# A change to a kernel

A Trainium2 kernel in Tile. Each change is traced through the code before it is run; then its result is given, and at the end why.

## The inputs

From the reference program:

~~~python
kernel_name = 'mk_prb_d1_jaxref_r2_d10c29'
_drawn_inputs = setup_inputs
def setup_inputs(seed: int=0):
    np.random.seed(seed)
    _w = jnp.asarray
    def _L0_attn_setup():
        import jax, jax.numpy as jnp
        import numpy as np
        B, S, D, H = (4, 1024, 512, 16)
        HD = D // H
        key = jax.random.key(seed)
        ks = jax.random.split(key, 5)
        s = 1.0 / np.sqrt(D)
        return {'x': jax.random.normal(ks[0], (B, S, D), dtype=jnp.float32), 'W_attn': jax.random.normal(ks[1], (D, 3 * D), dtype=jnp.float32) * s, 'b_attn': jnp.zeros((3 * D,), dtype=jnp.float32), 'W_proj': jax.random.normal(ks[2], (D, D), dtype=jnp.float32) * s, 'b_proj': jnp.zeros((D,), dtype=jnp.float32)}
    _L0_attn_in = _L0_attn_setup()
    def _L0_ffn_setup():
        import jax, jax.numpy as jnp
        import numpy as np
        BLOCK = 16
        _GRID = jnp.array([0.0, 0.5, 1.0, 1.5, 2.0, 3.0, 4.0, 6.0], dtype=jnp.float32)
        _MID = jnp.array([0.25, 0.75, 1.25, 1.75, 2.5, 3.5, 5.0], dtype=jnp.float32)
        def fp4_quant_dequant(x):
            shape = x.shape
            xb = x.reshape(shape[:-1] + (shape[-1] // BLOCK, BLOCK))
            scale = jnp.max(jnp.abs(xb), axis=-1, keepdims=True) / 6.0
            scale = jnp.maximum(scale, jnp.float32(1e-12))
            xn = xb / scale
            idx = jnp.searchsorted(_MID, jnp.abs(xn))
            q = _GRID[idx] * jnp.sign(xn) * scale
            return q.reshape(shape)
        def fp4_linear(x, w):
            xq = fp4_quant_dequant(x)
            wq = fp4_quant_dequant(w)
            return jnp.einsum('bsk,nk->bsn', xq, wq)
        key = jax.random.key(seed)
        k1, k2, k3, k4 = jax.random.split(key, 4)
        H, I = (512, 1408)
        x = jax.random.normal(k1, (4, 2048, H), dtype=jnp.float32)
        w_gate = jax.random.normal(k2, (I, H), dtype=jnp.float32) * 0.02
        w_up = jax.random.normal(k3, (I, H), dtype=jnp.float32) * 0.02
        w_down = jax.random.normal(k4, (H, I), dtype=jnp.float32) * 0.02
        return {'x': x, 'w_gate': w_gate, 'w_up': w_up, 'w_down': w_down}
    _L0_ffn_in = _L0_ffn_setup()
    _d = {'L0_attn_x': _L0_attn_in['x'], 'L0_attn_W_attn': _L0_attn_in['W_attn'], 'L0_attn_b_attn': _L0_attn_in['b_attn'], 'L0_attn_W_proj': _L0_attn_in['W_proj'], 'L0_attn_b_proj': _L0_attn_in['b_proj'], 'L0_ffn_w_gate': _L0_ffn_in['w_gate'], 'L0_ffn_w_up': _L0_ffn_in['w_up'], 'L0_ffn_w_down': _L0_ffn_in['w_down']}
    _x0 = _d['L0_attn_x']
    _d['L0_attn_x'] = jax.random.normal(jax.random.fold_in(jax.random.key(seed), 1), (8, 1024, 512), dtype=_x0.dtype)
    del _x0
    return _d
def setup_inputs(seed=0):
    import zlib
    import numpy as np
    out = dict(_drawn_inputs(seed))
    spreads = {'L0_attn_b_attn': (0.0, 0.1), 'L0_attn_b_proj': (0.0, 0.1)}
    factors = {}
    for name, (base, spread) in spreads.items():
        noise = np.random.default_rng([zlib.crc32(name.encode()), seed]).standard_normal(out[name].shape)
        drawn = base * np.exp(spread * noise) if base else spread * noise
        out[name] = jnp.asarray(drawn.astype(out[name].dtype))
    for name, factor in factors.items():
        out[name] = (out[name] * factor).astype(out[name].dtype)
    return out
~~~

## The kernel

This version passes the check below.

~~~python
from contextlib import ExitStack
import concourse.bass as bass
import concourse.tile as tile
from concourse import mybir
from concourse.masks import make_causal_mask, make_identity
from concourse._compat import with_exitstack
F32 = mybir.dt.float32
F32R = mybir.dt.float32r
BF16 = mybir.dt.bfloat16
I32 = mybir.dt.int32
AF = mybir.ActivationFunctionType
ALU = mybir.AluOpType
AX = mybir.AxisListType
PSUM = bass.MemoryType.PSUM
DRAM = bass.MemoryType.DRAM
P = 128
HEADS = 16
BLOCK = 16
EPS = 1e-5
MASKED = -1e30
@with_exitstack
def kernel_body(
    ctx: ExitStack,
    tc: tile.TileContext,
    x: bass.AP,
    w_attn: bass.AP,
    b_attn: bass.AP,
    w_proj: bass.AP,
    b_proj: bass.AP,
    w_gate: bass.AP,
    w_up: bass.AP,
    w_down: bass.AP,
    out: bass.AP,
):
    nc = tc.nc
    B, S, D = x.shape
    I = w_gate.shape[0]
    HD = D // HEADS
    NC = D // P
    NI = I // P
    NT = S // P
    QT = 2
    QW = QT * P
    HPC = P // HD
    QG = 4
    W = QG * P
    SCALE = HD**-0.5
    CW = 4 * P
    chunks = [(c, min(CW, I - c)) for c in range(0, I, CW)]
    const = ctx.enter_context(tc.tile_pool(name="const", bufs=1))
    p1 = ctx.enter_context(tc.tile_pool(name="p1", bufs=1))
    p2 = ctx.enter_context(tc.tile_pool(name="p2", bufs=2))
    p3 = ctx.enter_context(tc.tile_pool(name="p3", bufs=3))
    p4 = ctx.enter_context(tc.tile_pool(name="p4", bufs=4))
    dram = ctx.enter_context(tc.tile_pool(name="dram", bufs=2, space=DRAM))
    ps_s = ctx.enter_context(tc.tile_pool(name="ps_s", bufs=2, space=PSUM))
    ps_w = ctx.enter_context(tc.tile_pool(name="ps_w", bufs=2, space=PSUM))
    ps_g = ctx.enter_context(tc.tile_pool(name="ps_g", bufs=2, space=PSUM))
    ps_a = ctx.enter_context(tc.tile_pool(name="ps_a", bufs=1, space=PSUM))
    ident = const.tile([P, P], F32, name="ident")
    make_identity(nc, ident)
    mask = const.tile([P, P], F32, name="mask")
    make_causal_mask(nc, mask, mask_val=MASKED)
    power = const.tile([P, 1], F32, name="power")
    nc.gpsimd.memset(power, -0.5)
    ones_f = const.tile([P, P], F32, name="ones_f")
    nc.gpsimd.memset(ones_f, 1.0)
    ones = const.tile([P, P], F32R, name="ones")
    nc.vector.tensor_copy(ones, ones_f)
    shifts = []
    for k in range(2):
        sh = const.tile([P, QG, P], F32, name=f"shift{k}")
        nc.gpsimd.memset(sh, 0.0)
        shifts.append(sh)
    wp = const.tile([P, NC, D], F32, name="wp")
    bqk = const.tile([P, 2, NC], F32, name="bqk")
    bv = const.tile([P, NC], F32, name="bv")
    bp = const.tile([P, D], F32, name="bp")
    wgT = const.tile([P, NC, I], F32, name="wgT")
    wuT = const.tile([P, NC, I], F32, name="wuT")
    wdT = const.tile([P, NI, D], F32, name="wdT")
    def load_attention_weights():
        nc.sync.dma_start(out=bqk, in_=b_attn[0 : 2 * D].rearrange("(s c p) -> p s c", p=P, c=NC))
        nc.vector.tensor_scalar_mul(bqk[:, 0, :], bqk[:, 0, :], SCALE)
        nc.sync.dma_start(out=bv, in_=b_attn[2 * D : 3 * D].rearrange("(c p) -> p c", p=P))
        nc.sync.dma_start(out=bp, in_=b_proj.partition_broadcast(P))
        nc.sync.dma_start(out=wp, in_=w_proj.rearrange("(c p) f -> p c f", p=P))
    def quantised(src, w):
        nb = w // BLOCK
        blocks = lambda a: a.rearrange("p (n e) -> p n e", e=BLOCK)
        spread = lambda a: a.unsqueeze(2).broadcast_to([P, nb, BLOCK])
        scale = p4.tile([P, CW // BLOCK], F32, name="scale")[:, :nb]
        inv = p4.tile([P, CW // BLOCK], F32, name="inv")[:, :nb]
        nc.vector.tensor_reduce(scale, blocks(src), AX.X, ALU.max, apply_absolute_value=True)
        nc.vector.tensor_scalar(scale, scale, 1.0 / 6.0, 1e-12, ALU.mult, ALU.max)
        nc.vector.reciprocal(inv, scale)
        nc.vector.tensor_scalar_mul(inv, inv, 1.0 - 2.0**-24)
        xs = p2.tile([P, CW], F32, name="xs")[:, :w]
        step = p2.tile([P, CW], F32, name="step")[:, :w]
        nc.vector.tensor_tensor(blocks(xs), blocks(src), spread(inv), ALU.mult)
        nc.vector.tensor_scalar(
            step.bitcast(I32), xs.bitcast(I32), 0x7F800000, None, ALU.bitwise_and
        )
        nc.vector.tensor_scalar(step, step, 1.0, 1.5 * 2.0**22, ALU.max, ALU.mult)
        nc.vector.tensor_tensor(xs, xs, step, ALU.add)
        nc.vector.tensor_tensor(xs, xs, step, ALU.subtract)
        nc.vector.tensor_tensor(blocks(xs), blocks(xs), spread(scale), ALU.mult)
        return xs
    def transposed(dst, src, n, engine):
        pt = ps_g.tile([P, 512], F32, name="g")
        for i in range(n):
            nc.tensor.transpose(pt[:, i * P : (i + 1) * P], src[:, i * P : (i + 1) * P], ident)
        engine(dst, pt[:, : n * P].rearrange("p (n e) -> p n e", e=P))
    def quantise_weight(src, dst):
        rows, cols = src.shape
        for r in range(rows // P):
            for c in range(0, cols, CW):
                w = min(CW, cols - c)
                raw = p2.tile([P, CW], F32, name="hid")[:, :w]
                nc.sync.dma_start(out=raw, in_=src[r * P : (r + 1) * P, c : c + w])
                wq = quantised(raw, w)
                transposed(
                    dst[:, c // P : (c + w) // P, r * P : (r + 1) * P], wq, w // P, nc.scalar.copy
                )
    def prepare(b, t, xnT):
        i = t % QT
        xt = p2.tile([P, D], F32, name="xt")
        nc.sync.dma_start(out=xt, in_=x[b, t * P : (t + 1) * P, :])
        stats = p4.tile([P, 6], F32, name="stats")
        mv = p4.tile([P, 2], F32, name="mv")
        rstd = p4.tile([P, 1], F32, name="rstd")
        nc.vector.bn_stats(stats, xt)
        nc.vector.bn_aggr(mv, stats)
        nc.vector.tensor_scalar_add(rstd, mv[:, 1:2], EPS)
        nc.gpsimd.tensor_tensor(rstd, rstd, power, ALU.pow)
        xn = xt
        nc.vector.tensor_scalar(xn, xt, mv[:, 0:1], rstd, ALU.subtract, ALU.mult)
        transposed(xnT[:, :, i * P : (i + 1) * P], xn, NC, nc.scalar.copy)
        xq = quantised(xn, D)
        xqT = p1.tile([P, NC, P], F32, name="xqT")
        transposed(xqT, xq, NC, nc.scalar.copy)
        kept = dram.tile([P, NC, P], F32, name="xq_kept", bufs=NT + 4)
        nc.sync.dma_start(out=kept, in_=xqT)
        return kept
    def project(g, xnT, qk_kept, v_kept):
        wa_in = w_attn.rearrange("(c p) f -> p c f", p=P)
        def weights(col):
            wa = p2.tile([P, NC, 2 * P], F32, name="wa")
            nc.sync.dma_start(out=wa, in_=wa_in[:, :, col : col + 2 * P])
            return wa
        for s in range(2):
            for f in range(0, NC, 2):
                wa = weights(s * D + f * P)
                pq = ps_g.tile([P, 2, QW], F32, name="g")
                for j in range(2):
                    for c in range(NC):
                        nc.tensor.matmul(
                            pq[:, j, :],
                            lhsT=wa[:, c, j * P : (j + 1) * P],
                            rhs=xnT[:, c, :],
                            start=(c == 0),
                            stop=(c == NC - 1),
                        )
                full = p1.tile([P, 2, QW], F32, name="full")
                for j in range(2):
                    nc.scalar.activation(
                        full[:, j, :],
                        pq[:, j, :],
                        AF.Identity,
                        bias=bqk[:, s, f + j : f + j + 1],
                        scale=SCALE if s == 0 else 1.0,
                    )
                high = p2.tile([P, 2, QW], F32R, name="high")
                low = p2.tile([P, 2, QW], F32R, name="low")
                nc.vector.tensor_copy(high, full)
                nc.vector.tensor_tensor(low, full, high.bitcast(F32), ALU.subtract)
                for piece, part in ((0, high), (1, low)):
                    nc.sync.dma_start(
                        out=qk_kept[s, piece, f : f + 2, :, g * QW : (g + 1) * QW].rearrange("f p t -> p f t"),
                        in_=part.bitcast(F32),
                    )
        for f in range(0, NC, 2):
            wa = weights(2 * D + f * P)
            pv = ps_g.tile([P, QT, 2 * P], F32, name="g")
            for i in range(QT):
                for c in range(NC):
                    nc.tensor.matmul(
                        pv[:, i, :],
                        lhsT=xnT[:, c, i * P : (i + 1) * P],
                        rhs=wa[:, c, :],
                        start=(c == 0),
                        stop=(c == NC - 1),
                    )
            v = p1.tile([P, QT, 2 * P], F32, name="v")
            nc.scalar.copy(v, pv)
            nc.sync.dma_start(
                out=v_kept[g * QT : (g + 1) * QT, :, f * P : (f + 2) * P].rearrange("t p c -> p t c"), in_=v
            )
    def stack(pool, name, kept, pieces, f, t0):
        tl = pool.tile([P, HPC, W], F32R, name=name)
        for g, piece in enumerate(pieces):
            nc.sync.dma_start(
                out=tl.bitcast(F32)[g * HD : (g + 1) * HD],
                in_=kept[piece, f, :, t0 : t0 + W].rearrange("(r d) t -> d r t", d=HD),
            )
        return tl
    def attend(f, Q, qk_kept, v_kept, y_kept, ks, vs, sh):
        t0 = Q * W
        if Q == 0:
            ks.clear(), vs.clear()
        qs = stack(p2, "qs", qk_kept[0], (0, 0, 1, 1), f, t0)
        ks.append(stack(p3, "ks", qk_kept[1], (0, 1, 0, 1), f, t0))
        v = p3.tile([P, QG, P], F32, name="vs")
        nc.sync.dma_start(
            out=v, in_=v_kept[Q * QG : (Q + 1) * QG, :, f * P : (f + 1) * P].rearrange("t p c -> p t c")
        )
        vs.append(v)
        NH = QG * HPC
        top = p2.tile([P, 2, NH], F32, name="top")
        total = p2.tile([P, 2, NH], F32, name="total")
        for i in range(QG):
            for r in range(HPC):
                k = i * HPC + r
                for h in range(Q + 1):
                    n = W if h < Q else (i + 1) * P
                    sc = ps_s.tile([P, W], F32, name="s")
                    nc.tensor.matmul(
                        sc[:, :n],
                        lhsT=qs[:, r, i * P : (i + 1) * P],
                        rhs=ks[h][:, r, :n],
                        start=True,
                        stop=True,
                    )
                    if h == Q:
                        nc.vector.tensor_tensor(sc[:, n - P : n], sc[:, n - P : n], mask, ALU.add)
                    nc.vector.tensor_reduce(top[:, h, k : k + 1], sc[:, :n], AX.X, ALU.max, negate=True)
                    junk = p1.tile([P, W], BF16, name="junk")
                    nc.scalar.activation(
                        junk[:, :n],
                        sc[:, :n],
                        AF.Exp,
                        bias=top[:, h, k : k + 1],
                        accum_out=total[:, h, k : k + 1],
                    )
        neg = p2.tile([P, NH], F32, name="neg")
        if Q == 0:
            sums, tops = total[:, 0, :], top[:, 0, :]
        else:
            tops = p2.tile([P, NH], F32, name="tops")
            nc.vector.tensor_tensor(tops, top[:, 0, :], top[:, 1, :], ALU.min)
            less = p2.tile([P, 2, NH], F32, name="less")
            for h in range(2):
                nc.vector.tensor_tensor(less[:, h, :], tops, top[:, h, :], ALU.subtract)
            nc.scalar.activation(less, less, AF.Exp)
            nc.vector.tensor_tensor(less, less, total, ALU.mult)
            sums = p2.tile([P, NH], F32, name="sums")
            nc.vector.tensor_tensor(sums, less[:, 0, :], less[:, 1, :], ALU.add)
        logs = p2.tile([P, NH], F32, name="logs")
        nc.scalar.activation(logs, sums, AF.Ln)
        nc.vector.tensor_tensor(neg, tops, logs, ALU.subtract)
        high = p2.tile([P, NH], F32R, name="neg_high")
        nc.vector.tensor_copy(high, neg)
        sh4 = sh.rearrange("p i (r e) -> p i r e", e=HD)
        as4 = lambda a: a.rearrange("p (i r) -> p i r", r=HPC)
        nc.vector.tensor_copy(sh4[:, :, :, 0], as4(high.bitcast(F32)))
        nc.vector.tensor_tensor(sh4[:, :, :, 1], as4(neg), as4(high.bitcast(F32)), ALU.subtract)
        pt = ps_g.tile([P, W], F32, name="g")
        for i in range(QG):
            nc.tensor.transpose(pt[:, i * P : (i + 1) * P], sh[:, i, :], ident)
        shT = p2.tile([P, W], F32R, name="shT")
        nc.scalar.copy(shT, pt)
        y = ps_a.tile([P, W], F32, name="y")
        last = (Q + 1) * QG - 1
        for r0 in range(0, HPC, 2):
            for j in range(last + 1):
                h, jj = j // QG, j % QG
                q0 = jj * P if h == Q else 0
                pair = []
                for r in (r0, r0 + 1):
                    w = ps_w.tile([P, W], F32, name="w")
                    nc.tensor.matmul(
                        w[:, q0:],
                        lhsT=ones[r * HD : (r + 1) * HD, :],
                        rhs=shT[r * HD : (r + 1) * HD, q0:],
                        start=True,
                        stop=False,
                    )
                    pair.append(w)
                weights = []
                for r, w in zip((r0, r0 + 1), pair):
                    nc.tensor.matmul(
                        w[:, q0:],
                        lhsT=ks[h][:, r, jj * P : (jj + 1) * P],
                        rhs=qs[:, r, q0:],
                        start=False,
                        stop=True,
                    )
                    pr = p4.tile([P, W], F32, name="pr")
                    nc.scalar.activation(pr[:, q0:], w[:, q0:], AF.Exp)
                    if h == Q:
                        nc.gpsimd.affine_select(
                            out=pr[:, q0 : q0 + P],
                            in_=pr[:, q0 : q0 + P],
                            compare_op=ALU.is_ge,
                            fill=0.0,
                            base=0,
                            pattern=[[1, P]],
                            channel_multiplier=-1,
                        )
                    weights.append(pr)
                for r, pr in zip((r0, r0 + 1), weights):
                    nc.tensor.matmul(
                        y[r * HD : (r + 1) * HD, q0:],
                        lhsT=vs[h][:, jj, r * HD : (r + 1) * HD],
                        rhs=pr[:, q0:],
                        start=(j == 0),
                        stop=(j == last),
                        skip_group_check=True,
                    )
        ys = p1.tile([P, W], F32, name="ys")
        nc.scalar.activation(ys, y, AF.Identity, bias=bv[:, f : f + 1])
        nc.sync.dma_start(out=y_kept[f, :, t0 : t0 + W], in_=ys)
    def feed_forward(b, t, xq_kept):
        xqT = p3.tile([P, NC, P], F32, name="back")
        nc.sync.dma_start(out=xqT, in_=xq_kept)
        xr = p3.tile([P, D], F32, name="res")
        nc.sync.dma_start(out=xr, in_=x[b, t * P : (t + 1) * P, :])
        nc.gpsimd.tensor_tensor(xr, xr, bp, ALU.add)
        acc = ps_a.tile([P, D], F32, name="acc")
        for i0, w in chunks:
            gu = []
            for wT in (wgT, wuT):
                pg = ps_g.tile([P, CW], F32, name="g")
                for c in range(NC):
                    nc.tensor.matmul(
                        pg[:, :w],
                        lhsT=xqT[:, c, :],
                        rhs=wT[:, c, i0 : i0 + w],
                        start=(c == 0),
                        stop=(c == NC - 1),
                    )
                gu.append(pg)
            hid = p2.tile([P, CW], F32, name="hid")[:, :w]
            nc.scalar.activation(hid, gu[0][:, :w], AF.Silu)
            nc.vector.tensor_tensor(hid, hid, gu[1][:, :w], ALU.mult)
            hq = quantised(hid, w)
            hqT = p2.tile([P, CW // P, P], F32, name="hqT")
            transposed(hqT[:, : w // P, :], hq, w // P, nc.scalar.copy)
            for j in range(w // P):
                i = i0 // P + j
                nc.tensor.matmul(
                    acc, lhsT=hqT[:, j, :], rhs=wdT[:, i, :], start=(i == 0), stop=(i == NI - 1)
                )
        nc.vector.tensor_tensor(xr, acc, xr, ALU.add)
        kept = dram.tile([P, D], F32, name="part_kept", bufs=NT + 4)
        nc.sync.dma_start(out=kept, in_=xr)
        return kept
    def finish(b, t, y_kept, part_kept):
        yT = p3.tile([P, NC, P], F32, name="back")
        nc.sync.dma_start(out=yT, in_=y_kept[:, :, t * P : (t + 1) * P].rearrange("f p t -> p f t"))
        part = p3.tile([P, D], F32, name="res")
        nc.sync.dma_start(out=part, in_=part_kept)
        po = ps_g.tile([P, D], F32, name="g")
        for c in range(NC):
            nc.tensor.matmul(po, lhsT=yT[:, c, :], rhs=wp[:, c, :], start=(c == 0), stop=(c == NC - 1))
        nc.vector.tensor_tensor(part, po, part, ALU.add)
        nc.sync.dma_start(out=out[b, t * P : (t + 1) * P, :], in_=part)
    def kept_of_batch():
        qk = dram.tile([2, 2, NC, P, S], F32, name="qk_kept")
        v = dram.tile([NT, P, D], F32, name="v_kept")
        return qk, v, []
    def prepare_step(b, t, kept, xnTs):
        if t % QT == 0:
            xnTs.append(p1.tile([P, NC, QW], F32, name="xnT"))
        kept[2].append(prepare(b, t, xnTs[-1]))
        if t % QT == QT - 1:
            project(t // QT, xnTs[-1], kept[0], kept[1])
    load_attention_weights()
    xnTs = []
    now = kept_of_batch()
    for t in range(NT):
        prepare_step(0, t, now, xnTs)
        if t == 1:
            quantise_weight(w_gate, wgT)
            quantise_weight(w_up, wuT)
            quantise_weight(w_down, wdT)
    ks, vs = [], []
    for b in range(B):
        y_kept = dram.tile([NC, P, S], F32, name="y_kept")
        after = kept_of_batch() if b + 1 < B else None
        parts = []
        for u in range(NT):
            f, Q = u // 2, u % 2
            attend(f, Q, now[0], now[1], y_kept, ks, vs, shifts[u % 2])
            parts.append(feed_forward(b, u, now[2][u]))
            if after is not None:
                prepare_step(b + 1, u, after, xnTs)
        for t in range(NT):
            finish(b, t, y_kept, parts[t])
        now = after
_INS = [
    "L0_attn_x",
    "L0_attn_W_attn",
    "L0_attn_b_attn",
    "L0_attn_W_proj",
    "L0_attn_b_proj",
    "L0_ffn_w_gate",
    "L0_ffn_w_up",
    "L0_ffn_w_down",
]
_OUTS = [((8, 1024, 512), "float32")]
def kernel(**inputs):
    import numpy as _np
    import concourse.bacc as _bacc
    import concourse.tile as _tile
    from concourse import mybir as _mybir
    from concourse.bass_utils import run_bass_kernel_spmd as _run
    nc = _bacc.Bacc("TRN2", target_bir_lowering=False, num_devices=1)
    arrays, args = {}, []
    for name in _INS:
        a = _np.ascontiguousarray(inputs[name])
        arrays[f"in_{name}_dram"] = a
        args.append(nc.dram_tensor(f"in_{name}_dram", a.shape, _mybir.dt.from_np(a.dtype), kind="ExternalInput").ap())
    for i, (shape, dtype) in enumerate(_OUTS):
        dt = _mybir.dt.from_np(_np.dtype(dtype))
        args.append(nc.dram_tensor(f"out_{i}_dram", shape, dt, kind="ExternalOutput").ap())
    with _tile.TileContext(nc) as tc:
        kernel_body(tc, *args)
    r = _run(nc, [arrays], core_ids=[0])
    got = tuple(r.results[0][f"out_{i}_dram"] for i in range(len(_OUTS)))
    return got[0]
~~~

## The check

Each version is built for the chip and then run in the instruction-level simulator with its race detector on. The run must end, and the outputs must be finite and agree with the reference within bounds. A version can fail by a data race, a semaphore race, a deadlock, NaN or inf, wrong values, a read of memory that it has not written, or a refusal by the build. The simulator fills memory that was never written with NaN and refuses most reads of bytes that still belong to an earlier tile. Tile gives a tile its slot at its first write; tiles of one tag take their slots in the order in which the code first writes them, while other ready work may be reordered; a deadlock over slots is found when the kernel is built. The race detector takes semaphore waits and drains, with what follows from them, as order. Queue order serves between TensorE's matmuls and transposes, except in the row-tile case below; on another engine it does not order a compute instruction's write after an earlier compute instruction's read, whatever the distance. It also counts as data races, when nothing orders them, two engines on one PSUM bank and 32-partition quadrant, reads included; two matmuls from different row tiles of one tiling mode into one bank and quadrant; and two Pool instructions in which different Q7 cores both read or both write the same 16 partitions, the cores being counted from each operand's start partition. A wait on an engine's compute instruction covers its earlier compute instructions. Most reads of SBUF or PSUM bytes last written under another tensor's name are refused, padding included.

## Change 1, to the kernel above

~~~diff
--- before.py
+++ after.py
@@ -42,8 +42,13 @@
     QT = 2
     QW = QT * P
     HPC = P // HD
+    HU = 2
+    NU = HEADS // HU
+    assert NU == NT
     QG = 4
     W = QG * P
+    VW = HD + 1
+    AHEAD = 10
     SCALE = HD**-0.5
     CW = 4 * P
     chunks = [(c, min(CW, I - c)) for c in range(0, I, CW)]
@@ -52,7 +57,9 @@
     p2 = ctx.enter_context(tc.tile_pool(name="p2", bufs=2))
     p3 = ctx.enter_context(tc.tile_pool(name="p3", bufs=3))
     p4 = ctx.enter_context(tc.tile_pool(name="p4", bufs=4))
-    dram = ctx.enter_context(tc.tile_pool(name="dram", bufs=2, space=DRAM))
+    p5 = ctx.enter_context(tc.tile_pool(name="p5", bufs=5))
+    p8 = ctx.enter_context(tc.tile_pool(name="p8", bufs=8))
+    dram = ctx.enter_context(tc.tile_pool(name="dram", bufs=3, space=DRAM))
     ps_s = ctx.enter_context(tc.tile_pool(name="ps_s", bufs=2, space=PSUM))
     ps_w = ctx.enter_context(tc.tile_pool(name="ps_w", bufs=2, space=PSUM))
     ps_g = ctx.enter_context(tc.tile_pool(name="ps_g", bufs=2, space=PSUM))
@@ -63,29 +70,47 @@
     make_causal_mask(nc, mask, mask_val=MASKED)
     power = const.tile([P, 1], F32, name="power")
     nc.gpsimd.memset(power, -0.5)
-    ones_f = const.tile([P, P], F32, name="ones_f")
-    nc.gpsimd.memset(ones_f, 1.0)
-    ones = const.tile([P, P], F32R, name="ones")
-    nc.vector.tensor_copy(ones, ones_f)
-    shifts = []
+    pick_f = p1.tile([P, HPC, P], F32, name="full")
+    pick = const.tile([P, HPC, P], F32R, name="pick")
+    nc.gpsimd.memset(pick_f, 0.0)
+    for k in range(HPC):
+        nc.gpsimd.memset(pick_f[k * HD : (k + 1) * HD, k, :], 1.0)
+    nc.vector.tensor_copy(pick, pick_f)
+    shifts, v_outs = [], []
     for k in range(2):
         sh = const.tile([P, QG, P], F32, name=f"shift{k}")
         nc.gpsimd.memset(sh, 0.0)
         shifts.append(sh)
-    wp = const.tile([P, NC, D], F32, name="wp")
+        v = const.tile([P, QT, HEADS // 2, VW], F32, name=f"v{k}")
+        nc.gpsimd.memset(v, 1.0)
+        v_outs.append(v)
     bqk = const.tile([P, 2, NC], F32, name="bqk")
     bv = const.tile([P, NC], F32, name="bv")
     bp = const.tile([P, D], F32, name="bp")
     wgT = const.tile([P, NC, I], F32, name="wgT")
     wuT = const.tile([P, NC, I], F32, name="wuT")
     wdT = const.tile([P, NI, D], F32, name="wdT")
-    def load_attention_weights():
+    wa_in = w_attn.rearrange("(c p) f -> p c f", p=P)
+    wp_in = w_proj.rearrange("(c p) f -> p c f", p=P)
+    def weights(src, col):
+        wa = p2.tile([P, NC, 2 * P], F32, name="wa")
+        nc.sync.dma_start(out=wa, in_=src[:, :, col : col + 2 * P])
+        return wa
+    def load_biases():
         nc.sync.dma_start(out=bqk, in_=b_attn[0 : 2 * D].rearrange("(s c p) -> p s c", p=P, c=NC))
         nc.vector.tensor_scalar_mul(bqk[:, 0, :], bqk[:, 0, :], SCALE)
         nc.sync.dma_start(out=bv, in_=b_attn[2 * D : 3 * D].rearrange("(c p) -> p c", p=P))
         nc.sync.dma_start(out=bp, in_=b_proj.partition_broadcast(P))
-        nc.sync.dma_start(out=wp, in_=w_proj.rearrange("(c p) f -> p c f", p=P))
-    def quantised(src, w):
+        wide = p1.tile([P, NC, P], F32, name="xqT")
+        nc.vector.tensor_copy(wide, bv.unsqueeze(2).broadcast_to([P, NC, P]))
+        for half in range(2):
+            wp = weights(wp_in, half * 2 * P)
+            pb = ps_g.tile([P, 2 * P], F32, name="g")
+            for c in range(NC):
+                nc.tensor.matmul(pb, lhsT=wide[:, c, :], rhs=wp[:, c, :], start=(c == 0), stop=(c == NC - 1))
+            cols = slice(half * 2 * P, (half + 1) * 2 * P)
+            nc.vector.tensor_tensor(bp[:, cols], pb, bp[:, cols], ALU.add)
+    def quantised(src, w, xs):
         nb = w // BLOCK
         blocks = lambda a: a.rearrange("p (n e) -> p n e", e=BLOCK)
         spread = lambda a: a.unsqueeze(2).broadcast_to([P, nb, BLOCK])
@@ -95,7 +120,6 @@
         nc.vector.tensor_scalar(scale, scale, 1.0 / 6.0, 1e-12, ALU.mult, ALU.max)
         nc.vector.reciprocal(inv, scale)
         nc.vector.tensor_scalar_mul(inv, inv, 1.0 - 2.0**-24)
-        xs = p2.tile([P, CW], F32, name="xs")[:, :w]
         step = p2.tile([P, CW], F32, name="step")[:, :w]
         nc.vector.tensor_tensor(blocks(xs), blocks(src), spread(inv), ALU.mult)
         nc.vector.tensor_scalar(
@@ -118,11 +142,12 @@
                 w = min(CW, cols - c)
                 raw = p2.tile([P, CW], F32, name="hid")[:, :w]
                 nc.sync.dma_start(out=raw, in_=src[r * P : (r + 1) * P, c : c + w])
-                wq = quantised(raw, w)
+                wq = quantised(raw, w, raw)
                 transposed(
                     dst[:, c // P : (c + w) // P, r * P : (r + 1) * P], wq, w // P, nc.scalar.copy
                 )
-    def prepare(b, t, xnT):
+    def prepare(tl):
+        b, t = tl.b, tl.t
         i = t % QT
         xt = p2.tile([P, D], F32, name="xt")
         nc.sync.dma_start(out=xt, in_=x[b, t * P : (t + 1) * P, :])
@@ -135,22 +160,24 @@
         nc.gpsimd.tensor_tensor(rstd, rstd, power, ALU.pow)
         xn = xt
         nc.vector.tensor_scalar(xn, xt, mv[:, 0:1], rstd, ALU.subtract, ALU.mult)
-        transposed(xnT[:, :, i * P : (i + 1) * P], xn, NC, nc.scalar.copy)
-        xq = quantised(xn, D)
+        xq = quantised(xn, D, p1.tile([P, CW], F32, name="xs"))
+        yield 0.0
+        if i == 0:
+            tl.batch.xnT = p1.tile([P, NC, QW], F32, name="xnT")
+        transposed(tl.batch.xnT[:, :, i * P : (i + 1) * P], xn, NC, nc.scalar.copy)
+        yield 0.5
         xqT = p1.tile([P, NC, P], F32, name="xqT")
         transposed(xqT, xq, NC, nc.scalar.copy)
-        kept = dram.tile([P, NC, P], F32, name="xq_kept", bufs=NT + 4)
-        nc.sync.dma_start(out=kept, in_=xqT)
-        return kept
-    def project(g, xnT, qk_kept, v_kept):
-        wa_in = w_attn.rearrange("(c p) f -> p c f", p=P)
-        def weights(col):
-            wa = p2.tile([P, NC, 2 * P], F32, name="wa")
-            nc.sync.dma_start(out=wa, in_=wa_in[:, :, col : col + 2 * P])
-            return wa
+        tl.xq = dram.tile([P, NC, P], F32, name="xq_kept", bufs=AHEAD + 4)
+        nc.sync.dma_start(out=tl.xq, in_=xqT)
+        yield 0.5
+        if i == QT - 1:
+            yield from project(tl.batch, t // QT)
+    def project(batch, g):
+        xnT = batch.xnT
         for s in range(2):
             for f in range(0, NC, 2):
-                wa = weights(s * D + f * P)
+                wa = weights(wa_in, s * D + f * P)
                 pq = ps_g.tile([P, 2, QW], F32, name="g")
                 for j in range(2):
                     for c in range(NC):
@@ -170,17 +197,18 @@
                         bias=bqk[:, s, f + j : f + j + 1],
                         scale=SCALE if s == 0 else 1.0,
                     )
-                high = p2.tile([P, 2, QW], F32R, name="high")
-                low = p2.tile([P, 2, QW], F32R, name="low")
+                high = p1.tile([P, 2, QW], F32R, name="high")
+                low = p1.tile([P, 2, QW], F32R, name="low")
                 nc.vector.tensor_copy(high, full)
                 nc.vector.tensor_tensor(low, full, high.bitcast(F32), ALU.subtract)
                 for piece, part in ((0, high), (1, low)):
                     nc.sync.dma_start(
-                        out=qk_kept[s, piece, f : f + 2, :, g * QW : (g + 1) * QW].rearrange("f p t -> p f t"),
+                        out=batch.qk[s, piece, f : f + 2, :, g * QW : (g + 1) * QW].rearrange("f p t -> p f t"),
                         in_=part.bitcast(F32),
                     )
+                yield 3.4
         for f in range(0, NC, 2):
-            wa = weights(2 * D + f * P)
+            wa = weights(wa_in, 2 * D + f * P)
             pv = ps_g.tile([P, QT, 2 * P], F32, name="g")
             for i in range(QT):
                 for c in range(NC):
@@ -191,111 +219,113 @@
                         start=(c == 0),
                         stop=(c == NC - 1),
                     )
-            v = p1.tile([P, QT, 2 * P], F32, name="v")
-            nc.scalar.copy(v, pv)
+            v = v_outs[f // 2]
+            nc.scalar.copy(v[:, :, :, :HD], pv.rearrange("p i (h d) -> p i h d", d=HD))
+            h0 = f * HPC
             nc.sync.dma_start(
-                out=v_kept[g * QT : (g + 1) * QT, :, f * P : (f + 2) * P].rearrange("t p c -> p t c"), in_=v
+                out=batch.v[g * QT : (g + 1) * QT, :, h0 : h0 + HEADS // 2, :].rearrange("t p h e -> p t h e"),
+                in_=v,
             )
-    def stack(pool, name, kept, pieces, f, t0):
-        tl = pool.tile([P, HPC, W], F32R, name=name)
-        for g, piece in enumerate(pieces):
+            yield 3.4
+    def load_unit(un):
+        b, u = un.b, un.u
+        f, r0 = u * HU // HPC, u * HU % HPC
+        for name, s, pieces, lst in (("qs", 0, (0, 0, 1, 1), un.qs), ("ks", 1, (0, 1, 0, 1), un.ks)):
+            for h in range(2):
+                tl = p5.tile([P, HU, W], F32R, name=name)
+                for g, piece in enumerate(pieces):
+                    nc.sync.dma_start(
+                        out=tl.bitcast(F32)[g * HD : (g + 1) * HD],
+                        in_=un.batch.qk[s, piece, f, r0 * HD : (r0 + HU) * HD, h * W : (h + 1) * W].rearrange(
+                            "(r d) t -> d r t", d=HD
+                        ),
+                    )
+                lst.append(tl)
+        for h in range(2):
+            v = p5.tile([P, QG, HU, VW], F32, name="vs")
             nc.sync.dma_start(
-                out=tl.bitcast(F32)[g * HD : (g + 1) * HD],
-                in_=kept[piece, f, :, t0 : t0 + W].rearrange("(r d) t -> d r t", d=HD),
+                out=v,
+                in_=un.batch.v[h * QG : (h + 1) * QG, :, u * HU : (u + 1) * HU, :].rearrange("t p h e -> p t h e"),
             )
-        return tl
-    def attend(f, Q, qk_kept, v_kept, y_kept, ks, vs, sh):
-        t0 = Q * W
-        if Q == 0:
-            ks.clear(), vs.clear()
-        qs = stack(p2, "qs", qk_kept[0], (0, 0, 1, 1), f, t0)
-        ks.append(stack(p3, "ks", qk_kept[1], (0, 1, 0, 1), f, t0))
-        v = p3.tile([P, QG, P], F32, name="vs")
-        nc.sync.dma_start(
-            out=v, in_=v_kept[Q * QG : (Q + 1) * QG, :, f * P : (f + 1) * P].rearrange("t p c -> p t c")
-        )
-        vs.append(v)
-        NH = QG * HPC
-        top = p2.tile([P, 2, NH], F32, name="top")
-        total = p2.tile([P, 2, NH], F32, name="total")
-        for i in range(QG):
-            for r in range(HPC):
-                k = i * HPC + r
+            un.vs.append(v)
+    def maxima(un):
+        NK = NT * HU
+        neg = p2.tile([P, NK], F32, name="neg")
+        more = p2.tile([P, NK // 2], F32, name="more")
+        for t in range(NT):
+            Q, i = t // QG, t % QG
+            for r in range(HU):
+                k = t * HU + r
                 for h in range(Q + 1):
                     n = W if h < Q else (i + 1) * P
                     sc = ps_s.tile([P, W], F32, name="s")
                     nc.tensor.matmul(
                         sc[:, :n],
-                        lhsT=qs[:, r, i * P : (i + 1) * P],
-                        rhs=ks[h][:, r, :n],
+                        lhsT=un.qs[Q][:, r, i * P : (i + 1) * P],
+                        rhs=un.ks[h][:, r, :n],
                         start=True,
                         stop=True,
                     )
                     if h == Q:
                         nc.vector.tensor_tensor(sc[:, n - P : n], sc[:, n - P : n], mask, ALU.add)
-                    nc.vector.tensor_reduce(top[:, h, k : k + 1], sc[:, :n], AX.X, ALU.max, negate=True)
-                    junk = p1.tile([P, W], BF16, name="junk")
-                    nc.scalar.activation(
-                        junk[:, :n],
-                        sc[:, :n],
-                        AF.Exp,
-                        bias=top[:, h, k : k + 1],
-                        accum_out=total[:, h, k : k + 1],
-                    )
-        neg = p2.tile([P, NH], F32, name="neg")
-        if Q == 0:
-            sums, tops = total[:, 0, :], top[:, 0, :]
-        else:
-            tops = p2.tile([P, NH], F32, name="tops")
-            nc.vector.tensor_tensor(tops, top[:, 0, :], top[:, 1, :], ALU.min)
-            less = p2.tile([P, 2, NH], F32, name="less")
-            for h in range(2):
-                nc.vector.tensor_tensor(less[:, h, :], tops, top[:, h, :], ALU.subtract)
-            nc.scalar.activation(less, less, AF.Exp)
-            nc.vector.tensor_tensor(less, less, total, ALU.mult)
-            sums = p2.tile([P, NH], F32, name="sums")
-            nc.vector.tensor_tensor(sums, less[:, 0, :], less[:, 1, :], ALU.add)
-        logs = p2.tile([P, NH], F32, name="logs")
-        nc.scalar.activation(logs, sums, AF.Ln)
-        nc.vector.tensor_tensor(neg, tops, logs, ALU.subtract)
-        high = p2.tile([P, NH], F32R, name="neg_high")
+                    dst = neg[:, k : k + 1] if h == 0 else more[:, k - NK // 2 : k - NK // 2 + 1]
+                    nc.vector.tensor_reduce(dst, sc[:, :n], AX.X, ALU.max, negate=True)
+                    yield n * 0.00044
+        nc.vector.tensor_tensor(neg[:, NK // 2 :], neg[:, NK // 2 :], more, ALU.min)
+        high = p2.tile([P, NK], F32R, name="neg_high")
         nc.vector.tensor_copy(high, neg)
-        sh4 = sh.rearrange("p i (r e) -> p i r e", e=HD)
-        as4 = lambda a: a.rearrange("p (i r) -> p i r", r=HPC)
-        nc.vector.tensor_copy(sh4[:, :, :, 0], as4(high.bitcast(F32)))
-        nc.vector.tensor_tensor(sh4[:, :, :, 1], as4(neg), as4(high.bitcast(F32)), ALU.subtract)
+        sh = shifts[un.n % 2]
+        parts = sh.rearrange("p i (q r e) -> p q i r e", q=2, e=HD)
+        as_parts = lambda a: a.rearrange("p (q i r) -> p q i r", q=2, r=HU)
+        for q in range(2):
+            nc.vector.tensor_copy(parts[:, q, :, :, 0], as_parts(high.bitcast(F32))[:, q])
+            nc.vector.tensor_tensor(
+                parts[:, q, :, :, 1], as_parts(neg)[:, q], as_parts(high.bitcast(F32))[:, q], ALU.subtract
+            )
+        yield 0.0
         pt = ps_g.tile([P, W], F32, name="g")
         for i in range(QG):
             nc.tensor.transpose(pt[:, i * P : (i + 1) * P], sh[:, i, :], ident)
-        shT = p2.tile([P, W], F32R, name="shT")
-        nc.scalar.copy(shT, pt)
-        y = ps_a.tile([P, W], F32, name="y")
-        last = (Q + 1) * QG - 1
-        for r0 in range(0, HPC, 2):
+        un.shT = p2.tile([P, W], F32R, name="shT")
+        nc.scalar.copy(un.shT, pt)
+        yield 0.5
+    def weigh(un):
+        f, r0 = un.u * HU // HPC, un.u * HU % HPC
+        for Q in range(2):
+            y = ps_a.tile([P, W], F32, name="y")
+            last = (Q + 1) * QG - 1
+            waiting = []
+            def weighted():
+                spent = 0.35
+                for j, r, pr, q0 in waiting:
+                    h, jj = j // QG, j % QG
+                    nc.tensor.matmul(
+                        y[r * 2 * HD : r * 2 * HD + VW, q0:],
+                        lhsT=un.vs[h][:, jj, r, :],
+                        rhs=pr[:, q0:],
+                        start=(j == 0),
+                        stop=(j == last),
+                        skip_group_check=True,
+                    )
+                    spent += (W - q0) * 0.00088
+                return spent
             for j in range(last + 1):
                 h, jj = j // QG, j % QG
                 q0 = jj * P if h == Q else 0
-                pair = []
-                for r in (r0, r0 + 1):
+                fresh = []
+                for r in range(HU):
                     w = ps_w.tile([P, W], F32, name="w")
                     nc.tensor.matmul(
-                        w[:, q0:],
-                        lhsT=ones[r * HD : (r + 1) * HD, :],
-                        rhs=shT[r * HD : (r + 1) * HD, q0:],
-                        start=True,
-                        stop=False,
-                    )
-                    pair.append(w)
-                weights = []
-                for r, w in zip((r0, r0 + 1), pair):
+                        w[:, q0:], lhsT=pick[:, Q * HU + r, :], rhs=un.shT[:, q0:], start=True, stop=False
+                    )
                     nc.tensor.matmul(
                         w[:, q0:],
-                        lhsT=ks[h][:, r, jj * P : (jj + 1) * P],
-                        rhs=qs[:, r, q0:],
+                        lhsT=un.ks[h][:, r, jj * P : (jj + 1) * P],
+                        rhs=un.qs[Q][:, r, q0:],
                         start=False,
                         stop=True,
                     )
-                    pr = p4.tile([P, W], F32, name="pr")
+                    pr = p8.tile([P, W], F32, name="pr")
                     nc.scalar.activation(pr[:, q0:], w[:, q0:], AF.Exp)
                     if h == Q:
                         nc.gpsimd.affine_select(
@@ -307,97 +337,187 @@
                             pattern=[[1, P]],
                             channel_multiplier=-1,
                         )
-                    weights.append(pr)
-                for r, pr in zip((r0, r0 + 1), weights):
-                    nc.tensor.matmul(
-                        y[r * HD : (r + 1) * HD, q0:],
-                        lhsT=vs[h][:, jj, r * HD : (r + 1) * HD],
-                        rhs=pr[:, q0:],
-                        start=(j == 0),
-                        stop=(j == last),
-                        skip_group_check=True,
-                    )
-        ys = p1.tile([P, W], F32, name="ys")
-        nc.scalar.activation(ys, y, AF.Identity, bias=bv[:, f : f + 1])
-        nc.sync.dma_start(out=y_kept[f, :, t0 : t0 + W], in_=ys)
-    def feed_forward(b, t, xq_kept):
-        xqT = p3.tile([P, NC, P], F32, name="back")
-        nc.sync.dma_start(out=xqT, in_=xq_kept)
-        xr = p3.tile([P, D], F32, name="res")
-        nc.sync.dma_start(out=xr, in_=x[b, t * P : (t + 1) * P, :])
-        nc.gpsimd.tensor_tensor(xr, xr, bp, ALU.add)
-        acc = ps_a.tile([P, D], F32, name="acc")
-        for i0, w in chunks:
-            gu = []
-            for wT in (wgT, wuT):
-                pg = ps_g.tile([P, CW], F32, name="g")
-                for c in range(NC):
-                    nc.tensor.matmul(
-                        pg[:, :w],
-                        lhsT=xqT[:, c, :],
-                        rhs=wT[:, c, i0 : i0 + w],
-                        start=(c == 0),
-                        stop=(c == NC - 1),
-                    )
-                gu.append(pg)
-            hid = p2.tile([P, CW], F32, name="hid")[:, :w]
-            nc.scalar.activation(hid, gu[0][:, :w], AF.Silu)
-            nc.vector.tensor_tensor(hid, hid, gu[1][:, :w], ALU.mult)
-            hq = quantised(hid, w)
+                    fresh.append((j, r, pr, q0))
+                yield (W - q0) * 0.00044 * 4
+                if j % 2 == 1 and waiting:
+                    yield weighted()
+                    waiting = []
+                waiting += fresh
+            yield weighted()
+            yu = p2.tile([P, W], F32, name="yu")
+            nc.scalar.copy(yu, y)
+            for r in range(HU):
+                rows = (r0 + r) * HD
+                nc.sync.dma_start(
+                    out=un.batch.y[f, rows : rows + HD, Q * W : (Q + 1) * W], in_=yu[r * 2 * HD : r * 2 * HD + HD, :]
+                )
+                nc.sync.dma_start(
+                    out=un.batch.sums[un.u, r : r + 1, Q * W : (Q + 1) * W],
+                    in_=yu[r * 2 * HD + HD : r * 2 * HD + VW, :],
+                )
+            yield 0.0
+        flat = HU * S // P
+        over = lambda a: a.rearrange("r (p e) -> (r p) e", e=flat)
+        z = p2.tile([P, flat], F32, name="z")
+        nc.sync.dma_start(out=z, in_=over(un.batch.sums[un.u]))
+        nc.vector.reciprocal(z, z)
+        nc.sync.dma_start(out=over(un.batch.inverses[un.u]), in_=z)
+    def network(tiles):
+        before = None
+        def down(job):
+            tl, acc, hq, i0, w = job
             hqT = p2.tile([P, CW // P, P], F32, name="hqT")
             transposed(hqT[:, : w // P, :], hq, w // P, nc.scalar.copy)
+            yield 0.5
             for j in range(w // P):
                 i = i0 // P + j
                 nc.tensor.matmul(
                     acc, lhsT=hqT[:, j, :], rhs=wdT[:, i, :], start=(i == 0), stop=(i == NI - 1)
                 )
-        nc.vector.tensor_tensor(xr, acc, xr, ALU.add)
-        kept = dram.tile([P, D], F32, name="part_kept", bufs=NT + 4)
-        nc.sync.dma_start(out=kept, in_=xr)
-        return kept
-    def finish(b, t, y_kept, part_kept):
-        yT = p3.tile([P, NC, P], F32, name="back")
-        nc.sync.dma_start(out=yT, in_=y_kept[:, :, t * P : (t + 1) * P].rearrange("f p t -> p f t"))
-        part = p3.tile([P, D], F32, name="res")
-        nc.sync.dma_start(out=part, in_=part_kept)
+                if j % 2 == 1:
+                    yield 1.7
+            if i == NI - 1:
+                nc.vector.tensor_tensor(tl.xr, acc, tl.xr, ALU.add)
+                tl.part = dram.tile([P, D], F32, name="part_kept", bufs=2 * NT + 2)
+                nc.sync.dma_start(out=tl.part, in_=tl.xr)
+            yield 0.1
+        for tl in tiles:
+            xqT = p2.tile([P, NC, P], F32, name="xqT_in")
+            nc.sync.dma_start(out=xqT, in_=tl.xq)
+            tl.xr = p2.tile([P, D], F32, name="xr")
+            nc.sync.dma_start(out=tl.xr, in_=x[tl.b, tl.t * P : (tl.t + 1) * P, :])
+            nc.gpsimd.tensor_tensor(tl.xr, tl.xr, bp, ALU.add)
+            for i0, w in chunks:
+                gu = []
+                hid = p2.tile([P, CW], F32, name="hid")[:, :w]
+                for wT in (wgT, wuT):
+                    pg = ps_g.tile([P, CW], F32, name="g")
+                    for c in range(NC):
+                        nc.tensor.matmul(
+                            pg[:, :w],
+                            lhsT=xqT[:, c, :],
+                            rhs=wT[:, c, i0 : i0 + w],
+                            start=(c == 0),
+                            stop=(c == NC - 1),
+                        )
+                        if c == 1:
+                            yield 1.7
+                    if not gu:
+                        nc.scalar.activation(hid, pg[:, :w], AF.Silu)
+                    else:
+                        nc.vector.tensor_tensor(hid, hid, pg[:, :w], ALU.mult)
+                    gu.append(pg)
+                    yield 1.7
+                hq = quantised(hid, w, hid)
+                if before is not None:
+                    yield from down(before)
+                if i0 == 0:
+                    acc = ps_a.tile([P, D], F32, name="acc")
+                before = (tl, acc, hq, i0, w)
+        yield from down(before)
+    def finish(tl):
+        t = tl.t
+        yT = p2.tile([P, NC, P], F32, name="yT")
+        nc.sync.dma_start(out=yT, in_=tl.batch.y[:, :, t * P : (t + 1) * P].rearrange("f p t -> p f t"))
+        inv = p1.tile([P, NC, P], F32, name="inv_y")
+        for r in range(HPC):
+            nc.sync.dma_start(
+                out=inv[r * HD : (r + 1) * HD],
+                in_=tl.batch.inverses.rearrange("u h t -> (u h) t")
+                .rearrange("(f r) t -> r f t", r=HPC)[r, :, t * P : (t + 1) * P]
+                .partition_broadcast(HD),
+            )
+        part = p2.tile([P, D], F32, name="part")
+        nc.sync.dma_start(out=part, in_=tl.part)
+        nc.vector.tensor_tensor(yT, yT, inv, ALU.mult)
+        yield 0.0
         po = ps_g.tile([P, D], F32, name="g")
-        for c in range(NC):
-            nc.tensor.matmul(po, lhsT=yT[:, c, :], rhs=wp[:, c, :], start=(c == 0), stop=(c == NC - 1))
+        for half in range(2):
+            cols = slice(half * 2 * P, (half + 1) * 2 * P)
+            wp = weights(wp_in, half * 2 * P)
+            for c in range(NC):
+                nc.tensor.matmul(po[:, cols], lhsT=yT[:, c, :], rhs=wp[:, c, :], start=(c == 0), stop=(c == NC - 1))
         nc.vector.tensor_tensor(part, po, part, ALU.add)
-        nc.sync.dma_start(out=out[b, t * P : (t + 1) * P, :], in_=part)
-    def kept_of_batch():
-        qk = dram.tile([2, 2, NC, P, S], F32, name="qk_kept")
-        v = dram.tile([NT, P, D], F32, name="v_kept")
-        return qk, v, []
-    def prepare_step(b, t, kept, xnTs):
-        if t % QT == 0:
-            xnTs.append(p1.tile([P, NC, QW], F32, name="xnT"))
-        kept[2].append(prepare(b, t, xnTs[-1]))
-        if t % QT == QT - 1:
-            project(t // QT, xnTs[-1], kept[0], kept[1])
-    load_attention_weights()
-    xnTs = []
-    now = kept_of_batch()
-    for t in range(NT):
-        prepare_step(0, t, now, xnTs)
-        if t == 1:
-            quantise_weight(w_gate, wgT)
-            quantise_weight(w_up, wuT)
-            quantise_weight(w_down, wdT)
-    ks, vs = [], []
-    for b in range(B):
-        y_kept = dram.tile([NC, P, S], F32, name="y_kept")
-        after = kept_of_batch() if b + 1 < B else None
-        parts = []
-        for u in range(NT):
-            f, Q = u // 2, u % 2
-            attend(f, Q, now[0], now[1], y_kept, ks, vs, shifts[u % 2])
-            parts.append(feed_forward(b, u, now[2][u]))
-            if after is not None:
-                prepare_step(b + 1, u, after, xnTs)
-        for t in range(NT):
-            finish(b, t, y_kept, parts[t])
-        now = after
+        nc.sync.dma_start(out=out[tl.b, t * P : (t + 1) * P, :], in_=part)
+        yield 3.4
+    class Batch:
+        def __init__(self):
+            self.qk = dram.tile([2, 2, NC, P, S], F32, name="qk_kept")
+            self.v = dram.tile([NT, P, HEADS, VW], F32, name="v_kept")
+            self.y = dram.tile([NC, P, S], F32, name="y_kept")
+            self.sums = dram.tile([NU, HU, S], F32, name="sums_kept")
+            self.inverses = dram.tile([NU, HU, S], F32, name="inv_kept")
+    class Tile:
+        def __init__(self, n):
+            self.n, self.b, self.t = n, n // NT, n % NT
+    class Unit:
+        def __init__(self, n):
+            self.n, self.b, self.u = n, n // NU, n % NU
+            self.qs, self.ks, self.vs = [], [], []
+    def run(step):
+        for _ in step:
+            pass
+    def merge(streams):
+        live = [[0.0, total, step] for step, total in streams]
+        while live:
+            s = min(live, key=lambda s: s[0] / s[1])
+            try:
+                s[0] += next(s[2])
+            except StopIteration:
+                live.remove(s)
+    def up_to(step, total):
+        spent = 0.0
+        while spent < total:
+            try:
+                cost = next(step)
+            except StopIteration:
+                return
+            spent += cost
+            yield cost
+    N = B * NT
+    tiles = [Tile(n) for n in range(N)]
+    units = [Unit(n) for n in range(N)]
+    batches = []
+    def begin(n):
+        tl = tiles[n]
+        if tl.t == 0:
+            batches.append(Batch())
+        tl.batch = batches[tl.b]
+        return prepare(tl)
+    load_biases()
+    manual = tc.manual_schedule(engines={mybir.EngineType.PE})
+    with manual:
+        for n in range(AHEAD):
+            run(begin(n))
+            if n == 1:
+                quantise_weight(w_gate, wgT)
+                quantise_weight(w_up, wuT)
+                quantise_weight(w_down, wdT)
+        for un in units:
+            un.batch = None
+        net = network(tiles)
+        TILE = sum(2 * (3.4 if w == CW else 2.6) + 0.6 + w // P * 0.86 for _, w in chunks)
+        units[0].batch = batches[0]
+        load_unit(units[0])
+        units[1].batch = batches[0]
+        load_unit(units[1])
+        run(maxima(units[0]))
+        for n in range(N):
+            aside = []
+            if n + 2 < N:
+                units[n + 2].batch = batches[units[n + 2].b]
+                load_unit(units[n + 2])
+            if n + AHEAD < N:
+                aside.append((begin(n + AHEAD), 21.5 if n % QT == QT - 1 else 1.0))
+            if n >= NT + 1:
+                aside.append((finish(tiles[n - NT - 1]), 3.4))
+            streams = [(weigh(units[n]), 23.0), (up_to(net, TILE), TILE)] + aside
+            if n + 1 < N:
+                streams.append((maxima(units[n + 1]), 5.0))
+            merge(streams)
+        run(net)
+        for n in range(N - NT - 1, N):
+            run(finish(tiles[n]))
 _INS = [
     "L0_attn_x",
     "L0_attn_W_attn",
~~~

### Trace

1. Hunks in order.
- Constants HU=2, NU=8, VW=33, AHEAD=10; pools p5, p8; dram bufs 3. PSUM pools unchanged: s 2, w 2, g 2, y 1, acc 1 = 8 banks.
- `ones` becomes `pick` (via `pick_f`, tag "full"); const `v0`,`v1` preset to 1.0; resident `wp` removed, streamed under tag "wa"; bv folded into `bp` by matmul.
- `quantised` takes its destination; in place for `raw` and `hid`.
- `prepare`/`project` become generators; `high`/`low` move to p1; v stored with a ones column.
- `load_unit` (qs, ks, vs in p5); `maxima` (max only); `weigh` (`y` rows r*64..r*64+33, `yu`, `sums`, `z`, `inverses`).
- `network` delays `down` one chunk; `finish` scales by `inv_y`; driver merges streams under `tc.manual_schedule` for PE.

2. SBUF in KiB per partition.
- const: ident .5, mask .5, pick 2, shifts 4, v 2×2112 B = 4.125, bp 2, weights 3×22 = 66, small 0.1: 79.2.
- p1: full 2, xqT 2, xs 2, xnT 4, high 2, low 2, inv_y 2: 16.
- p2: wa 8; step, hid, xt, shT, yu, hqT, xqT_in, xr, yT, part 4 each = 40; neg, more, neg_high, z about 0.4: 48.4.
- p4 about 1.5; p5: qs 20, ks 20, vs 5×1056 B = 5.2; p8 16.
- Bytes: 81,100 + 16,384 + 49,600 + 1,500 + 46,240 + 16,384 ≈ 211,200. The Trainium skill, SBUF — State Buffer, gives about 208 KiB = 212,992 usable. It fits by about 1.7 KB, with the small tiles' padding estimated.

3. Slots of qs/ks/vs. Each unit takes 2 of 5. Units 0 and 1 take 4; at n=0 unit 2 takes the fifth, and its second tile waits for the release of `units[0].qs[0]` (after `weigh` Q=0), of `ks[0]` and `vs[0]` (during Q=1). Does `weigh(0)` need anything that waits behind those loads? `maxima(1)` uses unit 1, already loaded. The `network` and `prepare` DMAs share the sync queue, and PE matmuls that consume them are interleaved with `weigh(0)`. If the stalled load stood ahead of them in the queue with PE order pinned, a cycle would form. Only PE is listed as manual, and ready work of other tags may be reordered, so the `xqT_in` load can pass. The body of `manual_schedule` is left out. Tiles of one tag are first written in code order; qs, ks, vs of unit 2 block unit 3, loaded at n=1, and `maxima` of unit 2, which reads them at n=1. No certain cycle.

4. Tag "g" (2 banks) across yields. `pg` is held over `yield 1.7` at c==1; `transposed`, `pq`, `pv`, `po`, `pt` all write and evacuate before their yields. So one long holder and one transient: no cycle. Tag "hid" (2): chunk k+1 is written while chunk k awaits `down`; chunk k+2 is written after `down(k)`'s transposes in program order. `acc` (1): allocated after `down(before)` of the previous tile's last chunk, first written one chunk later. `xr` (2): tile n+1 loads while tile n finishes at chunk 0 of n+1. All close.

5. Does `finish(tiles[n-9])` find `tl.part` and `inverses`? Cost per tile in `network`: 3 chunks × 2 × 3.4 = 20.4, down 4.0+4.0+2.3 = 10.3, sum 30.7. TILE = 2×10.84 + 8.38 = 30.06. The two disagree by 0.64 per step, less overshoot; over 64 steps the lag is at most about 41, 1.4 tiles, against 9 of slack. `part_kept` has at most about 10 tiles live. `xq_kept` has a lead of 10 plus lag under 2. At n=9 batch 0's `weigh(7)` is complete in program order. `load_unit(units[8])` at n=6 needs tile 15 projected: `begin(15)` runs at n=5 with `merge` exhausting it. Batch 2 begins at n=6, batch 3 at n=14; batch 0's y is last read at n=16, batch 3's y first written at n=24, qk of batch 0 last read at n=5. Closed.

6. Shift layout. `parts` maps column (q*2+r)*32 + {0,1}; after the transpose `pick[:, Q*HU+r, :]` sums rows k*32..k*32+31, the other 30 being the memset zeros. `neg` column t*2+r equals (q i r); `more` covers k≥8, h=1; all 16 and 8 columns are written. `pick_f` memsets after the full memset have the same partition ownership if cores go by absolute partition; counted from the start partition, `pick_f[32:64]` is written by cores 0–1 after cores 2–3. Tile tracks this write-after-write on one tile with a wait, so it closes unless that wait is dropped.

7. Accumulation in `y`. r=0 writes partitions 0–32 (quadrants 0,1), r=1 writes 64–96 (quadrants 2,3). The Trainium skill, PSUM — Partial Sum Buffer, says a first matmul clears bits only on the quadrants it writes, so the two groups are independent. For Q=0: j=0,1 wait until j=3, j=2,3 flush after the loop; j=0 has q0=0 and start. `pr` live: at j=3, six tiles waiting or fresh plus two: j0..j3 = 8 of 8 slots, `weighted()` then releases j0..j2... in fact `waiting` at j=1 is j0 and is flushed there, so the peak is j1,j2,j3 = 6. Fine. `po` halves: the second start clears bits, not data, after the first group ended; correct. All operands use full K=128, so no row tiles.

8. Read of `y`: `nc.scalar.copy(yu, y)` reads all 128 partitions × 512. Who writes partitions 33–63 and 97–127? The only writer is `y[r * 2 * HD : r * 2 * HD + VW, q0:]`, 33 rows from 0 and from 64; no memset. The passing version wrote r*32..r*32+32 for four heads, all 128. So at unit 0, Q=0 the ScalarE copy reads 62 partitions never written under this tile. Bank y belongs to ps_a only, so on first use they are unwritten (NaN fill), and on later uses they are not written under the new tile. The check lists a read of unwritten memory as failure. The DMAs from `yu` take only rows 0–32 and 64–96, so NaN would not reach the output; a NaN check on the copy's data could report it instead.

9. Remaining. `v_outs` column 32 is memset 1.0 and DMAed whole; written. `sums[u]` both rows, both halves written before `z` loads; flat=16, (r p) = 2×64 = 128. `inverses` index u*2+h = f*4+r matches yT partitions r*32. Bias fold: softmax rows sum to 1, so bv·Wp added to bp is right; `wide` gives every output row the same value. In-place `quantised`: `src` is last read by the multiply that writes `xs`, same addresses.

10. Weighing. A build refusal is possible (space margin under 2 KB, 33-column output at partition 64, manual schedule), as is a slot deadlock, but none is shown by the printed lines. The read of step 8 is certain on every schedule and comes in the first `weigh`. The forecast is failure by a read of unwritten PSUM in `nc.scalar.copy(yu, y)`.

Verdict before the run: it reads memory that it has not written, or goes out of bounds (chance of passing: 10 in 100).

### Result

The version read memory that it had not written, or went out of bounds.

~~~text
RuntimeError: Attempt to read data for psum tensor y_1969 (id: 112) accessed memory that's partially uninitialized
~~~

## Trying a fix

Step 8 found it: the message's psum tensor `y_1969` is the tile `y`, and "partially uninitialized" fits partitions 33–63 and 97–127 in `nc.scalar.copy(yu, y)`. The repair here is to read only the two written bands; the DMAs need nothing else, so no fill is required.

~~~diff
--- before.py
+++ after.py
@@ -346,5 +346,7 @@
             yield weighted()
             yu = p2.tile([P, W], F32, name="yu")
-            nc.scalar.copy(yu, y)
+            for r in range(HU):
+                band = slice(r * 2 * HD, r * 2 * HD + VW)
+                nc.scalar.copy(yu[band, :], y[band, :])
             for r in range(HU):
                 rows = (r0 + r) * HD
~~~

Each copy reads 33 partitions, from 0 or 64, that the `j == 0` matmul wrote over all 512 columns; both `yu` DMAs stay inside these bands. No tile is added, so space is unchanged. The remaining risk is a later fault that the early stop hid: a race in the merged streams, or the `inverses` path. These look closed from the code, which makes a pass more likely than not. Chance of passing: 77 in 100.

The patched version passed the check.

The pass confirms that the two 33-row copies removed the refused read and that no later fault stood behind it, in the simulator only; the version was not run on a chip. The patch cures the fault: it adds no fill, and keeps the layout of the change. Its cost is a second ScalarE copy per `Q`. The untouched `pick_f` memsets were not tested alone.

## Why change 1 failed

The deciding rule is the check's own: most reads of memory never written are refused, this ScalarE copy's included, whether or not the values are used later. Before the change, four 32-row head outputs left no gap for the whole-tile read. Only the checker objects: the Trainium skill, PSUM — Partial Sum Buffer, says that bytes a matmul leaves unwritten keep old data and stay readable, and no DMA takes the gap rows.

The trace in hindsight. Step 8 decided it, with the right cause and the right 62 partitions.

Step 7 is false in "j=0,1 wait until j=3, j=2,3 flush after the loop": j=0 flushes at j=1, j=1 and j=2 flush at j=3, and j=3 flushes after the loop. Its "8 of 8 slots" is also false; the peak is 6, as the step then corrected. Step 5's "9 of slack" is too high: `tl.part` of a tile is written only after the first chunk of the next tile, so the slack is a little under 8 tiles. That is still far above the lag, so its conclusion stands.

Step 3 rested on the left-out `manual_schedule`, step 6 on an assumed Tile wait between the `pick_f` memsets, and step 2 on estimated padding. The patched version keeps all of those lines, so space, slot deadlock, the 33-row output at partition 64 and the memset order are settled for the build and simulator only.

To carry over. When a change leaves any part of a tile unwritten, such as partitions between or after the matmul outputs packed in a PSUM tile, list the written ranges and compare them with every read of the tile, the evacuating copy first.
